# A change to a kernel

A Trainium2 kernel in raw Bass. Each change is traced through the code before it is run; then its result is given, and at the end why.

## The inputs

From the reference program:

~~~python
kernel_name = 'mk_recurrent_d2_jaxref_r8_d9c046'
~~~

The reference program's inputs, by name, type and shape:

~~~text
L0_attn_x: float32 [4, 1024, 128]
L0_attn_Wq: float32 [128, 128]
L0_attn_bq: float32 [128]
L0_attn_Wk: float32 [128, 128]
L0_attn_bk: float32 [128]
L0_attn_Wv: float32 [128, 128]
L0_attn_bv: float32 [128]
L0_attn_Wo: float32 [128, 128]
L0_attn_bo: float32 [128]
L0_attn_rel_table: float32 [255, 8]
L0_ffn_gate_w: float32 [128, 8]
L0_ffn_gate_b: float32 [8]
L0_ffn_expert_w: float32 [8, 128, 128]
L0_ffn_expert_b: float32 [8, 128]
L1_attn_Wq: float32 [128, 128]
L1_attn_Wk: float32 [128, 128]
L1_attn_Wv: float32 [128, 128]
L1_attn_Wo: float32 [128, 128]
L1_attn_lq1: float32 [8]
L1_attn_lk1: float32 [8]
L1_attn_lq2: float32 [8]
L1_attn_lk2: float32 [8]
L1_ffn_router_w: float32 [8, 128]
L1_ffn_w1: float32 [8, 256, 128]
L1_ffn_b1: float32 [8, 256]
L1_ffn_w2: float32 [8, 128, 256]
L1_ffn_b2: float32 [8, 128]
~~~

## The kernel

This version passes the check below. Parts that the changes do not touch are left out, as marked.

~~~python
import concourse.bass as bass
from concourse import mybir
from collections import namedtuple
from contextlib import ExitStack
import numpy as np
F32 = mybir.dt.float32
BF16 = mybir.dt.bfloat16
ALU = mybir.AluOpType
ACT = mybir.ActivationFunctionType
AX = mybir.AxisListType
P = 128
B, S, D = 4, 1024, 128
T = B * S
# ... lines 14 to 16 left out
H = 16
DH = 8
PAIRS = H // 2
NB = S // P
SLOTS = 6
# ... lines 22 to 25 left out
ROWS = SLOTS * DH
HALF = P // 2
KD = HALF + ROWS
KM = ROWS + 3
MAXLEN = 128
# ... lines 31 to 45 left out
QR = 4
NR = 2
def position_table_rows(rel):
# ... lines 49 to 51 left out
    for a in range(2):
        rows = rel[np.clip(HALF * a + MAXLEN - 1 - v - late, 0, 2 * MAXLEN - 2)].T
        out[HALF * a:HALF * a + ROWS] = np.tile(rows, (SLOTS, 1))
# ... lines 55 to 60 left out
Step = namedtuple("Step", "kind u jb part n k need first last before room", defaults=(None,) * 10)
def block_order(layer, u):
    k = u % NB
    return k if layer == 0 else (NB - 1 - k // 2 if k % 2 == 0 else k // 2)
def is_near(layer, ib, jb):
    return layer == 0 and abs(ib - jb) <= 1
# ... lines 67 to 77 stand in the diff
     "nsub": (4.61, -1.79), "nexp": (3.27, -0.96), "exp": (1.05, 0.77), "av": (3.46, 2.63),
     "out": (3.47, -1.8)},
    {"max": (-0.8, 0.88), "mrow": (-1.23, -3.79), "msplit": (-0.49, -0.06), "exp": (1.26, 0.87),
     "av": (1.88, 0.48), "out": (-1.53, -0)}]
NEAR_BY, STAY = (274, 309), (0.03, 0.4)
class Task:
    def __init__(self, engine, step, cost, after, aim, slot_of=None):
        self.engine, self.step, self.cost, self.after, self.aim, self.slot_of = engine, step, cost, after, aim, slot_of
        self.end, self.open, self.then = None, 0, []
def attention_tasks(layer):
    tasks, aim, far_list = {}, AIM[layer], []
    seen, told = COST["seen"], COST["told"]
    def add(engine, step, cost, after, share=0., aimed=None, slot_of=None):
        at, width = aim[aimed or step.kind]
        key = (engine, step.kind, step.u, step.jb, step.part)
        tasks[key] = Task(engine, step, cost, [(k, t) for k, t in after if k is not None], step.u + at + width * share, slot_of)
        return key
# ... lines 95 to 101 stand in the diff
        ib = block_order(layer, u)
        keys = NB if layer == 0 else ib + 1
        fars = [jb for jb in range(keys) if not is_near(layer, ib, jb)]
        nears = [jb for jb in range(keys) if is_near(layer, ib, jb)]
        loaded = [(last("ocopy", u - QR), COST["q_in"])]
        copies, maxima, taken = {}, [], []
        if layer == 0:
# ... lines 109 to 115 left out
            chain = last("maxt", u - 1)
            for c in range(CH):
                for k, jb in enumerate(nears[1:]):
                    final = jb == nears[-1]
                    chain = add("dve", Step("nmax", u, jb, c, first=k == 0, last=final), COST["nlast" if final else "nmax"],
                                [(copies[jb, c], told), (copies[nears[0], c], told), (chain, 0)], c / 2 + k / 4)
            for i, (jb, c) in enumerate((jb, c) for jb in fars for c in range(2)):
# ... lines 123 to 129 stand in the diff
            for seg, (j0, j1) in enumerate(far_keys(ib)):
                if j1 > j0:
                    g = min(4, 512 // (j1 - j0))
# ... lines 133 to 156 stand in the diff
        for k, jb in enumerate(nears):
            order.insert(min(len(order), 2 + 2 * k), jb)
        values = []
        for k, jb in enumerate(order):
            after = [(last("ocopy", u - 1), told)]
            if jb in fars:
# ... lines 163 to 169 stand in the diff
                    done.setdefault(("first", u), made)
                after.append((far_list[-1] if far_list else None, 0))
            value = add("pe", Step("av", u, jb), COST["av"], after + [(exps[jb, c], told) for c in range(2)], k / len(order))
# ... lines 173 to 175 left out
            done["av", u, jb - ib] = value
# ... lines 177 to 189 left out
def attention_plan(layer):
    tasks = attention_tasks(layer)
    for t in tasks.values():
        for k, _ in t.after:
            tasks[k].then.append(t)
            t.open += 1
    plan = {e: [] for e in ("pe", "act", "dve", "pool", "sp")}
    free, ready = dict.fromkeys(plan, 0), {e: [t for t in tasks.values() if t.engine == e and t.open == 0] for e in plan}
    shape, slots, holder, queue = "rows", [0] * SLOTS2, {}, {"act": [], "dve": []}
# ... lines 199 to 201 left out
    while any(ready.values()):
        choice = None
        for e in plan:
# ... lines 205 to 211 stand in the diff
                    at = max(at, min(idle))
                if t.slot_of and queue[e][0] != t.slot_of:
                    continue
                if e == "pe" and t.step.kind in ("mrow", "oback", "oturn"):
                    if misc_held:
                        continue
                    at = max(at, misc_free)
# ... lines 219 to 225 stand in the diff
                    choice = at, t
        at, t = choice
# ... lines 228 to 239 stand in the diff
                queue["dve" if it.kind in ("max", "maxt") else "act"].append(key)
                it = it._replace(n=n)
            misc_held |= it.kind in ("mrow", "oback", "oturn")
        t.end = free[e] = at + cost
        if t.slot_of:
# ... lines 245 to 251 stand in the diff
        for v in t.then:
            v.open -= 1
            if v.open == 0:
                ready[v.engine].append(v)
    return numbered(layer, plan)
def numbered(layer, plan):
    made, users, count = {}, [None] * SLOTS2, {"dve": 0, "act": 0, "far": 0, "misc": 0, "av": 0}
    firsts, lasts = {}, {}
    for e in ("pe", "dve"):
        for it in plan[e]:
            firsts.setdefault((e, it.kind, it.u), it)
            lasts[e, it.kind, it.u] = it
    for n, it in enumerate(x for x in plan["pool"] if x.kind == "nsub"):
        made["nsub", it.u, it.jb, it.part] = n
    for n, it in enumerate(x for x in plan["act"] if x.kind == "nexp"):
        made["nexp", it.u, it.jb, it.part] = n
    def total(kind, u, jb=None):
        return max(v for k, v in made.items() if k[:2] == (kind, u) and jb in (None, k[2]))
# ... lines 270 to 276 stand in the diff
            made[it.kind, it.u, it.jb, it.part] = count[side]
            count[side] += 1
            if it.kind == "exp":
                if it.part == 0:
                    made["far", it.u, it.jb, None] = count["far"]
                    count["far"] += 1
                it = it._replace(need=made["far", it.u, it.jb, None])
        elif it.kind == "av":
            near = is_near(layer, block_order(layer, it.u), it.jb)
            it = it._replace(need=total("nexp" if near else "exp", it.u, it.jb), k=count["av"],
                             n=None if near else made["far", it.u, it.jb, None], **edge)
            made["av", it.u, it.jb, None] = count["av"]
            if not near:
                made["left", it.n] = count["av"]
            count["av"] += 1
        elif it.kind in ("mrow", "oback", "oturn"):
            it = it._replace(k=count["misc"])
            count["misc"] += 1
# ... lines 295 to 308 stand in the diff
            it = it._replace(need=total("av", it.u))
        act.append(it)
    dve = []
    for it in plan["dve"]:
        if it.kind in ("max", "maxt"):
            it = it._replace(k=made[it.kind, it.u, it.jb, it.part], first=firsts["dve", it.kind, it.u] == it,
                             last=lasts["dve", it.kind, it.u] == it)
        elif it.kind == "nmax":
            start = max(0, block_order(0, it.u) - 1)
            it = it._replace(need=max(made["near", it.u, jb, it.part] for jb in ((start, it.jb) if it.first else (it.jb,))))
# ... lines 319 to 330 stand in the diff
        def sb(name, shape, dt=F32):
            return ctx.enter_context(nc.sbuf_tensor(name, shape, dt))
        def sem(name):
            return ctx.enter_context(nc.semaphore(name))
        def dram(name, shape, dt=F32):
            return nc.dram_tensor(name, shape, dt, kind="Internal").ap()
        bank = ctx.enter_context(nc.psum_tensor("bank", [P, 8, 512], F32))
        eye = sb("eye", [P, P])
        eye_b = sb("eye_b", [P, P], BF16)
        mask_b = sb("mask_b", [P, 2, P], BF16)
        rank = sb("rank", [P, GT, E])
        levels = sb("levels", [KD, 2])
        rel_t = sb("rel_t", [KD, YW], BF16)
        col = sb("col", [P, 5])
        bk2 = sb("bk2", [P, 2])
# ... lines 346 to 352 stand in the diff
        lam_s = sb("lam_s", [P, 4])
        w = {}
        for layer in range(2):
            w["o", layer] = sb(f"wo{layer}", [P, P])
        gate_w = [sb("gate_w0", [P, E]), sb("gate_w1", [P, E])]
        out_b = [sb("out_b0", [E, P]), sb("out_b1", [E, P])]
        KS = sb("KS", [P, 2, 2, PAIRS, S], BF16)
        QS = sb("QS", [P, QR, PAIRS, 2, P], BF16)
        QN = sb("QN", [KD, NR, PAIRS, HALF, 2, 2], BF16)
        QP = sb("QP", [KD, NR, HALF, H, 2], BF16)
        VV = sb("VV", [P, 2, NB, 168])
        newton = sb("newton", [P, 8])
# ... lines 365 to 370 stand in the diff
        setup_done = sem("setup_done")
        lam_exp = sem("lam_exp")
        lam_sum = sem("lam_sum")
        setup = ctx.enter_context(ExitStack())
        def setup_sb(name, shape, dt=F32):
            return setup.enter_context(nc.sbuf_tensor(name, shape, dt))
# ... lines 377 to 389 left out
        with nc.Block() as block:
            @block.sync
            def _(sp):
                for dst, src in loads:
                    sp.dma_start(dst, src).then_inc(weights_in, 16)
            @block.gpsimd
            def _(pool):
                pool.memset(QN[:, :, :, :, :, :].bitcast(F32), 0.0)
# ... lines 398 to 409 stand in the diff
            def _(dve):
                dve.memset(KS[:, 0, :, :, :].bitcast(F32), TWO_ONES)
# ... lines 412 to 433 left out
            def _(act):
# ... lines 435 to 458 left out
        def token_stage(layer, x_src, stage):
# ... lines 460 to 462 left out
            v_ones = sem(n + "v_ones")
            def local(name, shape, dt=F32):
                return stage.enter_context(nc.sbuf_tensor(f"{n}{name}", shape, dt))
# ... lines 466 to 489 left out
            x_in, x_free = sem(n + "x_in"), sem(n + "x_free")
            xn_ready, xt_psum, xt_ready = sem(n + "xn_ready"), sem(n + "xt_psum"), sem(n + "xt_ready")
            proj_psum, proj_used = sem(n + "proj_psum"), sem(n + "proj_used")
            f_ready, p1_ready, r_ready, p2_ready = (sem(n + s) for s in ("f_ready", "p1_ready", "r_ready", "p2_ready"))
            parts_ready, v_ready, qk_stored, v_stored = (sem(n + s) for s in ("parts_ready", "v_ready", "qk_stored", "v_stored"))
            logits_psum, c_ready, ct_psum, ct_ready, bias_psum, bias_used = (
                sem(n + s) for s in ("logits_psum", "c_ready", "ct_psum", "ct_ready", "bias_psum", "bias_used"))
            diff_ready, lean_ready = sem(n + "diff_ready"), sem(n + "lean_ready")
            hid_psum, hid_ready = sem(n + "hid_psum"), sem(n + "hid_ready")
            y_psum, y_used = sem(n + "y_psum"), sem(n + "y_used")
            acc_ready, ge_ready, g_ready, g_stored = (sem(n + s) for s in ("acc_ready", "ge_ready", "g_ready", "g_stored"))
            expert_in, proj_in = sem(n + "expert_in"), sem(n + "proj_in")
# ... lines 502 to 531 left out
            with nc.Block() as block:
                @block.gpsimd
                def _(pool):
                    pool.dma_start(X[:, :, :], x_v[0]).then_inc(x_in, 16)
                    pool.memset(VA[:, :, :, VD:VD + 1], 1.0).then_inc(v_ones, 1)
                    def parts(f):
                        pool.wait_ge(p1_ready, f + 1)
                        pool.tensor_tensor(FR[:, 0:streams, :], FQ[:, 0:streams, :], PARTS[:, 0, 0:streams, :],
                                           ALU.subtract).then_inc(r_ready, 1)
                        pool.wait_ge(p2_ready, f + 1)
                        pool.tensor_tensor(PARTS[:, 2, 0:streams, :], FR[:, 0:streams, :], PARTS[:, 1, 0:streams, :],
                                           ALU.subtract).then_inc(parts_ready, 1)
# ... lines 544 to 550 left out
                def _(sp):
                    def store_v(f):
                        sp.wait_ge(v_ready, f + 1)
                        sp.dma_start(v_v[f], VA[:, :, :, :].rearrange("p t h d -> p t (h d)")).then_inc(v_stored, 16)
                    def store_qk(b, c):
                        f, span = 2 * b + c, slice(c * GROUP, (c + 1) * GROUP)
                        sp.wait_ge(parts_ready, f + 1)
                        for s in range(streams):
                            for part, s0, ns, step in (QRUNS if s == 0 else KRUNS):
                                for hh in range(2):
                                    half = PARTS[hh * HALF:(hh + 1) * HALF, part, s, :]
                                    sp.dma_start(qk_dram[s][b][hh, s0:s0 + step * (ns - 1) + 1:step, :, :, span].rearrange("s d p t -> (d p) s t"),
                                                 half[:, None, :].broadcast_to([HALF, ns, GROUP])).then_inc(qk_stored, 16)
                    def store_gate(f):
                        sp.wait_ge(g_ready, f + 1)
                        sp.dma_start(g_v[f], G[:, :, :]).then_inc(g_stored, 16)
                    for name in "qkv":
                        sp.dma_start(w[name, layer][:, :], ins[f"W{name}{layer}"]).then_inc(proj_in, 16)
                    for to, src in expert_loads:
                        sp.dma_start(to, src).then_inc(expert_in, 16)
                    sp.wait_ge(v_ones, 1)
# ... lines 572 to 581 left out
                    sp.wait_ge(v_stored, 16 * GROUPS + 1)
                    sp.wait_ge(qk_stored, 96 * streams * GROUPS + 1)
                    sp.wait_ge(g_stored, 16 * GROUPS + 1)
                @block.scalar
                def _(act):
                    if layer == 0:
                        act.wait_ge(setup_done, 2)
                    def body(kind, f, p, k):
# ... lines 590 to 596 left out
                        if kind == "gate":
# ... lines 598 to 601 left out
                            else:
                                act.activation(GE[:, :, :], ACC[:, p, :, :], ACT.Tanh, scale=0.5)
                                act.activation(HA[:, :, :], ACC[:, p, :, :], ACT.Copy, scale=0.5).then_inc(ge_ready, 1)
                        if kind == "front" and k == 1:
                            act.wait_ge(xt_psum, f + 1)
                            act.activation(XT[:, p, :], bank[:, SMALL, :], ACT.Copy).then_inc(xt_ready, 1)
# ... lines 608 to 617 left out
                        if kind == "front" and k == 3:
                            act.wait_ge(qk_stored, f * 96 * streams + 1)
                            act.wait_ge(f_ready, f + 1)
                            act.activation(PARTS[:, 0, 0:streams, :], FQ[:, 0:streams, :], ACT.Copy).then_inc(p1_ready, 1)
                        if kind == "front" and k == 4 and layer == 1:
                            act.wait_ge(diff_ready, f + 1)
                            act.activation(lean[:, :], MX[:, 2, :], ACT.Tanh, scale=0.5).then_inc(lean_ready, 1)
                        if kind == "front" and k == 6:
                            act.wait_ge(ct_psum, f + 1)
                            act.activation(CT[:, :], bank[0:E, SMALL, :], ACT.Copy).then_inc(ct_ready, 1)
                        if kind == "front" and k == 7:
                            act.wait_ge(r_ready, f + 1)
                            act.activation(PARTS[:, 1, 0:streams, :], FR[:, 0:streams, :], ACT.Copy).then_inc(p2_ready, 1)
# ... lines 631 to 635 left out
                def _(pe):
# ... lines 637 to 703 left out
                def _(dve):
# ... lines 705 to 761 left out
                    def route(f, p):
# ... lines 763 to 773 left out
                        else:
# ... lines 775 to 777 left out
                            dve.tensor_tensor(MX[:, 2, :], MX[:, 1, :], MX[:, 0, :], ALU.subtract).then_inc(diff_ready, 1)
# ... lines 779 to 814 left out
        def attention_stage(layer, x_src, dst, stage):
            plan = attention_plan(layer)
            n = f"a{layer}_"
            def local(name, shape, dt=F32):
                return stage.enter_context(nc.sbuf_tensor(f"{n}{name}", shape, dt))
            EX = local("EX", [P, ER[layer], H, P])
            if layer == 0:
                SN = local("SN", [P, 2, 3, CH, CQ * H * 2])
                MB = local("MB", [P, H, P])
                PN = local("PN", [P, CQ * H * 2])
                PM = local("PM", [P, H, P])
            else:
                M3 = local("M3", [P, H, 3])
                ON = local("ON", [P, H, 2 * DH])
                OD = local("OD", [P, PAIRS, 2 * DH])
                OQ = local("OQ", [P, PAIRS, 2 * DH])
                SS = local("SS", [P, PAIRS])
                RS = local("RS", [P, PAIRS])
# ... lines 833 to 839 stand in the diff
            OT = local("OT", [P, P])
            XG = local("XG", [P, 2, 2, P])
            XO = local("XO", [P, 2, P])
            kv_in = [sem(n + f"kv_in{i}") for i in range(2)]
            q_in = [sem(n + f"q_in{i}") for i in range(QR)]
            m_in = [sem(n + f"m_in{i}") for i in range(QR)]
            max_psum, max_used = sem(n + "max_psum"), sem(n + "max_used")
            perm_done, pm_ready = sem(n + "perm_done"), sem(n + "pm_ready")
            m_ready, m_psum, m_split = sem(n + "m_ready"), sem(n + "m_psum"), sem(n + "m_split")
            act_psum, act_done, av_done = sem(n + "act_psum"), sem(n + "act_done"), sem(n + "av_done")
            nsub_done, nexp_done, m_copied = sem(n + "nsub_done"), sem(n + "nexp_done"), sem(n + "m_copied")
            o_copied, ob_psum, o_normed, ot_psum, ot_ready, s_psum = (
# ... lines 852 to 857 stand in the diff
            VD = DH * (1 + layer)
            VH = H if layer == 0 else PAIRS
# ... lines 860 to 864 left out
            AV, MISC = 2 * SLOTS2, 2 * SLOTS2 + 1
# ... lines 866 to 869 left out
            def near(u, jb):
# ... lines 871 to 877 left out
            def as_banks(a, half):
                return a[:, 8 * half:8 * half + 8, :].rearrange("p (k hh) i -> p hh k i", hh=2)
# ... lines 880 to 898 left out
            def far_scores(pe, it, rows):
# ... lines 900 to 906 left out
                if masked:
                    for hh in range(2):
                        last = pe.matmul(bank[:, 2 * it.n + hh, :].rearrange("p (h i) -> p h i", h=4), eye_b[:, :],
                                         mask_b[:, 1:2, :].broadcast_to([P, 4, P]), start=False, stop=True,
                                         skip_group_check=True)
                return last
            def row_scores(pe, it):
                seg, p0, g, j0, width = it.part
                for k in range(g):
                    for hh in range(2):
                        rows = slice(hh * HALF, hh * HALF + ROWS)
# ... lines 918 to 920 left out
                if seg == 0:
                    for hh in range(2):
                        last = pe.matmul(bank[:, 2 * it.n + hh, :].rearrange("p (h j) -> p h j", h=4), eye_b[:, :],
                                         mask_b[:, 0:1, :].broadcast_to([P, 4, P]), start=False, stop=True,
                                         skip_group_check=True)
                return last
            with nc.Block() as block:
                @block.sync
                def _(sp):
                    def load_q(u):
                        r, i0 = u % QR, block_of(u) * P
                        for half in range(2):
                            for hh in range(2):
                                if layer == 0 or hh == half:
                                    src = qk_dram[0][u // NB][hh].rearrange("s d p t -> (s d) p t")
                                    sp.dma_start(QS[half * HALF:half * HALF + ROWS, r, :, hh, :], src[:, :, i0:i0 + P]).then_inc(q_in[r], 16)
                    def load_kv(b):
# ... lines 938 to 942 left out
                        sp.dma_start(VV[:, b % 2, :, 0:VH * (VD + 1)], v_v[b]).then_inc(kv_in[b % 2], 16)
# ... lines 944 to 948 left out
                    for it in plan["sp"]:
                        u = it.u
                        if it.kind == "msplit":
                            sp.wait_ge(m_split, u + 1)
                            for hh in range(2):
                                for k in range(3):
# ... lines 955 to 960 stand in the diff
                                load_q(u + QR)
                            if u % NB == NB - 1 and u // NB + 2 < B:
                                load_kv(u // NB + 2)
                        if it.kind == "final":
                            sp.wait_ge(final_done, u + 1)
                            if layer == 0:
                                sp.dma_start(dst.rearrange("(u p) d -> u p d", p=P)[row_of(u)], XO[:, u % 2, :])\
                                  .then_inc(stored[u % 2], 16)
                            else:
                                natural = dst.rearrange("(u a i) d -> u i a d", a=2, i=HALF)[row_of(u)]
                                sp.dma_start(natural, XO[:, u % 2, :]).then_inc(stored[u % 2], 16)
                    for r in range(2):
                        sp.wait_ge(stored[r], 16 * UNITS // 2)
                @block.gpsimd
                def _(pool):
# ... lines 976 to 983 left out
                    for it in plan["pool"]:
                        u = it.u
                        if it.kind == "perm":
                            r, q = u % NR, u % QR
                            pool.wait_ge(q_in[q], QD * (u // QR + 1))
                            if u >= NR:
                                pool.wait_ge(act_psum, it.need + 1)
                            for a in range(2):
                                rows = slice(a * HALF, a * HALF + ROWS)
                                pool.tensor_copy(QN[rows, r, :, :, a, :], QS[rows, q, :, a, :].rearrange("k p (q b) -> k p q b", b=2))
                                last = pool.tensor_copy(QP[rows, r, :, :, a],
                                                        QS[rows, q, :, :, :].rearrange("k p h (q b) -> k q (p h) b", b=2)[:, :, :, a])
                                if a == 0:
                                    pool.drain()
# ... lines 998 to 1017 stand in the diff
                            pool.tensor_tensor(OD[:, :, :], both[:, :, 0, :], both[:, :, 1, :], ALU.add)
                            pool.drain()
                            pool.tensor_tensor(OQ[:, :, :], OD[:, :, :], OD[:, :, :], ALU.mult)
# ... lines 1021 to 1031 left out
                            pool.tensor_tensor(OF[:, :].rearrange("p (h d) -> p h d", d=VD), OD[:, :, :],
                                              RS[:, :, None].broadcast_to([P, PAIRS, VD]), ALU.mult)\
                               .then_inc(o_normed, 1)
                        elif it.kind == "final" and u + 2 < UNITS:
                            load_xg(u + 2)
                @block.scalar
# ... lines 1038 to 1053 stand in the diff
                            act.activation(as_banks(EX[:, it.need % ER[layer]], part), by_head, ACT.Exp, scale=SCALE).then_inc(act_done, 1)
                        elif kind == "nexp":
                            act.wait_ge(nsub_done, it.need + 1)
                            sn = near_buffer(u, jb)[:, part, :]
                            act.activation(sn, sn, ACT.Exp, scale=SCALE).then_inc(nexp_done, 1)
                        elif kind == "ocopy":
                            act.wait_ge(av_done, it.need + 1)
                            if u:
                                act.wait_ge(ob_psum, u)
# ... lines 1063 to 1071 stand in the diff
                            act.wait_ge(ot_psum, u + 1)
                            act.activation(OT[:, :], bank[:, MISC, 0:P], ACT.Copy).then_inc(ot_ready, 1)
                @block.tensor
                def _(pe):
                    def slot_free(it):
                        if it.before is not None:
                            side, k = it.before
                            pe.wait_ge(max_used if side == "dve" else act_done, k + 1)
                    units, batches = set(), set()
# ... lines 1081 to 1087 stand in the diff
                                batches.add(u // NB)
                                pe.wait_ge(kv_in[u // NB % 2], KVD * (u // NB // 2 + 1))
                            if u not in units:
                                units.add(u)
                                pe.wait_ge(q_in[r], QD * (u // QR + 1))
                        if kind == "max" and layer == 0:
                            far_scores(pe, it, ROWS).then_inc(max_psum, 1)
                        elif kind == "near":
                            pe.wait_ge(perm_done, u + 1)
                            near_scores(pe, it).then_inc(act_psum, 1)
                        elif kind == "max":
                            row_scores(pe, it).then_inc(max_psum, 1)
                        elif kind == "maxt":
                            pe.wait_ge(pm_ready, u + 1)
                            for k in range(8):
                                last = pe.transpose(bank[:, 2 * it.n + k // 4, k % 4 * P:(k % 4 + 1) * P], PM[:, 8 * part + k, :], eye[:, :])
                            last.then_inc(max_psum, 1)
                        elif kind == "mrow":
                            if it.k:
# ... lines 1107 to 1123 stand in the diff
                                pe.wait_ge(nexp_done, it.need + 1)
                            else:
                                pe.wait_ge(act_done, it.need + 1)
                            if it.first and u:
                                pe.wait_ge(o_copied, u)
                            for h in range(H):
# ... lines 1130 to 1138 left out
                        elif kind == "oback":
                            if it.k:
                                pe.wait_ge(misc_used, it.k)
# ... lines 1142 to 1145 left out
                        elif kind == "oturn":
                            if it.k:
                                pe.wait_ge(misc_used, it.k)
                            pe.wait_ge(o_normed, u + 1)
                            pe.transpose(bank[:, MISC, 0:P], OF[:, :], eye[:, :]).then_inc(ot_psum, 1)
# ... lines 1151 to 1158 left out
                def _(dve):
                    fresh = set()
                    for it in plan["dve"]:
                        kind, u, jb, part = it.kind, it.u, it.jb, it.part
                        if kind in ("max", "maxt"):
                            dve.wait_ge(max_psum, it.k + 1)
                            mb = slot_banks(it)
                        if kind == "max" and layer == 0:
# ... lines 1167 to 1171 left out
                            dve.tensor_tensor(pm, mb.rearrange("p hh (k i) -> p hh k i", k=4), pm, ALU.max).then_inc(max_used, 1)
# ... lines 1173 to 1175 left out
                        elif kind == "nmax":
                            dve.wait_ge(act_done, it.need + 1)
                            before = near_buffer(u, jb - 1)[:, part, :] if it.first else PN[:, :]
                            if it.last:
                                dve.tensor_tensor(as_near(PM, part), near_view(near_buffer(u, jb)[:, part, :]), near_view(before), ALU.max)
                            else:
# ... lines 1182 to 1187 stand in the diff
                                dve.drain()
                                dve.sem_inc(m_ready, 1)
                        elif kind == "max":
                            seg, p0, g, j0, width = part
                            if it.first and u >= 2:
                                dve.wait_ge(m_psum, u - 1)
                            segs = 1 + sum(j > i for i, j in far_keys(block_of(u)))
                            target = M[:, u % 2, :] if segs == 1 else M3[:, :, seg]
                            dve.tensor_reduce(target.rearrange("p (hh k) -> p hh k", hh=2)[:, :, p0:p0 + g],
                                              mb[:, :, 0:g * width].rearrange("p hh (k j) -> p hh k j", k=g),
                                              AX.X, ALU.max).then_inc(max_used, 1)
                            if it.last:
                                dve.drain()
                                if segs > 1:
# ... lines 1202 to 1219 stand in the diff
                            dve.reciprocal(RC[:, :], o[:, :, VD])
                            dve.drain()
                            if layer == 0:
                                dve.tensor_tensor(OF[:, :].rearrange("p (h d) -> p h d", d=VD), o[:, :, 0:VD],
                                                  RC[:, :, None].broadcast_to([P, H, VD]), ALU.mult)\
                                   .then_inc(misc_used, 1)
                                dve.drain()
                                dve.sem_inc(o_normed, 1)
                            else:
# ... lines 1229 to 1231 left out
                                dve.tensor_tensor(ON[:, :, :], o[:, :, 0:VD], RC[:, :, None].broadcast_to([P, H, VD]),
                                                  ALU.mult).then_inc(misc_used, 1)
                                dve.drain()
                                dve.sem_inc(on_ready, 1)
                        elif kind == "final":
# ... lines 1237 to 1241 left out
                            dve.tensor_tensor(XO[:, r, :], bank[:, MISC, P:2 * P], XG[:, r, 1, :], ALU.mult)\
                               .then_inc(misc_used, 1)
# ... lines 1244 to 1246 left out
        for layer, (src, dst) in enumerate(((xf, x_mid), (x_mid, out))):
# ... lines 1248 to 1251 left out
def kernel(L0_attn_x, L0_attn_Wq, L0_attn_bq, L0_attn_Wk, L0_attn_bk, L0_attn_Wv, L0_attn_bv, L0_attn_Wo, L0_attn_bo,
# ... lines 1253 to 1257 left out
    def rows(a):
# ... lines 1259 to 1294 left out
~~~

## The check

Each version is built for the chip and then run in the instruction-level simulator with its race detector on. The run must end, and the outputs must be finite and agree with the reference within bounds. A version can fail by a data race, a semaphore race, a deadlock, NaN or inf, wrong values, a read of memory that it has not written, or a refusal by the build. The simulator fills memory that was never written with NaN and refuses most reads of bytes that still belong to an earlier tile.

## Change 1, to the kernel above

~~~diff
--- before.py
+++ after.py
@@ -67,11 +67,12 @@
 def far_keys(ib):
     width = ib * P
     return [(0, width)] if width <= 512 else [(0, 512), (512, width)]
-COST = {"far": 264, "near": 1270, "maxt": 880, "mb": 230, "av": 870, "mrow": 110, "oback": 440, "oturn": 110, "oproj": 430,
-        "mask": 450, "switch": 150, "evict": 1028, "nexp": 1068, "ocopy": 600, "oturned": 277, "mcopy": 277,
+COST = {"far": 264, "near": 1270, "maxt": 880, "mstore": 400, "mb": 700, "av": 870, "mrow": 110, "oback": 440, "oturn": 110, "oproj": 430,
+        "mask": 450, "evict": 1028, "nexp": 1068, "ocopy": 600, "oturned": 277, "mcopy": 277,
         "take": 1221, "nmax": 1225, "nlast": 2100, "split": 1300, "onorm": (613, 1056), "final": 750,
-        "nsub": 2645, "perm": 6480, "orms": 8540, "rows": 4000, "seen": 310, "told": 80, "rows_in": 2100, "q_in": 5700}
-SHAPE = {"max": "rows", "exp": "rows", "mb": "rows", "near": "all", "av": "columns"}
+        "nsub": 2645, "perm": 6480, "orms": 8540, "rows": 4000, "seen": 310, "told": 80, "rows_in": 2100, "mb_in": 4000, "q_in": 5700}
+SHAPE = {"max": "rows", "exp": "rows", "av": "columns"}
+SWITCH = {"rows": {"columns": 115, "all": 120}, "columns": {"rows": 175, "all": 180}, "all": {"rows": 90, "columns": 90}}
 AIM = [
     {"perm": (1.63, -2.74), "near": (-0.45, 0.3), "nmax": (0.36, -1.17), "max": (-0.04, 0.61),
      "maxt": (0.44, 0.13), "mrow": (-1.4, 5.87), "msplit": (-1.46, 1.23), "mb": (-2.61, -1.71),
@@ -95,7 +96,7 @@
     def ring(step, cost, taker, taken, after, share, taker_after=()):
         made = add("pe", step, cost, list(after) + [(k, 0) for k, _ in taker_after if step.kind != "exp"], share)
         return made, add(taker, step, taken, [(made, seen)] + list(taker_after), share, slot_of=made)
-    done, split_by = {}, "dve" if layer == 0 else "pool"
+    done = {}
     def last(name, u):
         return done.get((name, u))
     for u in range(UNITS):
@@ -123,7 +124,7 @@
                 maxima.append(ring(Step("max", u, jb, c), COST["far"], "dve", COST["take"], loaded, i / 12, [(chain, 0)]))
             for c in range(2):
                 taken.append(ring(Step("maxt", u, None, c), COST["maxt"], "dve", COST["take"],
-                                  [(k, told + 60) for _, k in maxima], c / 2, [(last("msplit", u - 2), 0)])[1])
+                                  [(k, told + 60) for _, k in maxima], c / 2, [(last("mrow", u - 2), seen)])[1])
             done["maxt", u] = taken[-1]
         else:
             m = [Step("max", u, ib, (0, p0, 4, ib * P, P)) for p0 in (0, 4)]
@@ -133,24 +134,22 @@
                     m += [Step("max", u, None, (1 + seg, p0, g, j0, j1 - j0)) for p0 in range(0, PAIRS, g)]
             for i, step in enumerate(m):
                 columns = 2 * step.part[2] * step.part[4]
-                cost = columns * 0.258 + (COST["mask"] + COST["switch"] if step.jb == ib else 0)
+                cost = columns * 0.258 + (COST["mask"] + SWITCH["rows"]["all"] if step.jb == ib else 0)
                 taken.append(ring(step, cost, "dve", columns * 1.035 + 160, loaded, i / len(m), [(last("mrow", u - 2), seen)])[1])
         ready = told + 60 + (300 if layer else 0)
         done["mrow", u] = add("pe", Step("mrow", u), COST["mrow"], [(k, ready) for k in taken] + [(last("first", u - 2), 0)])
-        if layer == 0:
-            split = add("dve", Step("msplit", u), COST["split"], [(done["mrow", u], seen)])
-        else:
-            split = add("act", Step("mcopy", u), COST["mcopy"], [(done["mrow", u], seen), (last("msplit", u - 1), told)], aimed="msplit")
-            split = add("pool", Step("msplit", u), COST["split"], [(split, told)])
-        done["msplit", u] = split
-        rows = [(add("sp", Step("msplit", u), COST["rows"], [(split, told)]), COST["rows_in"])]
+        copied = add("act", Step("mcopy", u), COST["mcopy"], [(done["mrow", u], seen), (last("msplit", u - 2), told),
+                                                              (last("mstore", u - 2), COST["rows_in"])], aimed="msplit")
+        done["msplit", u] = add("pool", Step("msplit", u), COST["split"], [(copied, told)])
+        rows = [(add("sp", Step("msplit", u), COST["rows"], [(done["msplit", u], told)]), COST["rows_in"])]
         exps = {}
         if layer == 0:
-            mb = [ring(Step("mb", u, None, c), COST["mb"], "act", COST["evict"], rows, c / 2,
-                       [(k, told) for k in done.get(("nsub", u - 1), [])]) for c in range(2)]
-            done["first", u] = mb[0][0]
+            done["mstore", u] = add("sp", Step("mstore", u), COST["mstore"], [(copied, told), (last("mb", u - 2), COST["mb_in"])],
+                                    aimed="msplit")
+            done["mb", u] = add("sp", Step("mb", u), COST["mb"], [(done["mstore", u], COST["rows_in"])]
+                                + [(k, told) for k in done.get(("nsub", u - 1), [])])
             for i, (jb, c) in enumerate((jb, c) for jb in nears for c in range(CH)):
-                sub = add("pool", Step("nsub", u, jb, c), COST["nsub"], [(k, told) for _, k in mb], i / 6)
+                sub = add("pool", Step("nsub", u, jb, c), COST["nsub"], [(done["mb", u], COST["mb_in"])], i / 6)
                 done.setdefault(("nsub", u), []).append(sub)
                 exps[jb, c] = add("act", Step("nexp", u, jb, c), COST["nexp"], [(sub, told)], i / 6)
         order = list(fars)
@@ -163,7 +162,7 @@
                 g = len(far_list)
                 room = [(far_list[g - ER[layer]], seen)] if g >= ER[layer] else []
                 for c in range(2):
-                    cost = COST["far"] + (COST["mask"] + COST["switch"] if layer == 1 and jb == ib else 0)
+                    cost = COST["far"] + (COST["mask"] + SWITCH["rows"]["all"] if layer == 1 and jb == ib else 0)
                     made, exps[jb, c] = ring(Step("exp", u, jb, c), cost, "act", COST["evict"], rows + [(last("exp", 0), 0)],
                                              k / len(order), room)
                     done["exp", 0] = made
@@ -205,7 +204,7 @@
             open_steps = []
             for t in ready[e]:
                 at = start(t)
-                if e == "pe" and t.step.kind in ("max", "maxt", "near", "mb", "exp"):
+                if e == "pe" and t.step.kind in ("max", "maxt", "near", "exp"):
                     idle = [x for n, x in enumerate(slots) if n not in holder.values()]
                     if not idle:
                         continue
@@ -219,7 +218,7 @@
                 open_steps.append((at, t))
             if open_steps:
                 first = min(at for at, _ in open_steps)
-                stay = [STAY[layer] * (e == "pe" and SHAPE.get(t.step.kind, "turn") == shape) for _, t in open_steps]
+                stay = [STAY[layer] * (e == "pe" and SHAPE.get(t.step.kind, "all") == shape) for _, t in open_steps]
                 aim, at, _, t = min((t.aim - s, at, n, t) for n, ((at, t), s) in enumerate(zip(open_steps, stay))
                                     if at <= first + NEAR_BY[layer])
                 if choice is None or at < choice[0]:
@@ -228,12 +227,12 @@
         e, it = t.engine, t.step
         cost = t.cost
         if e == "pe":
-            wanted = SHAPE.get(it.kind, "turn")
-            cost += COST["switch"] * (wanted != shape)
+            wanted = SHAPE.get(it.kind, "all")
+            cost += SWITCH[shape].get(wanted, 0)
             shape = wanted
             if layer == 1 and it.jb == block_order(1, it.u) and it.kind in ("max", "exp"):
                 shape = "all"
-            if it.kind in ("max", "maxt", "near", "mb", "exp"):
+            if it.kind in ("max", "maxt", "near", "exp"):
                 n = min((x, n) for n, x in enumerate(slots) if n not in holder.values())[1]
                 key = ("pe", it.kind, it.u, it.jb, it.part)
                 holder[key] = n
@@ -245,7 +244,7 @@
             it = it._replace(n=holder.pop(t.slot_of))
             slots[it.n] = t.end + COST["told"]
             queue[e].pop(0)
-        if it.kind in ("mcopy", "onorm") or (e == "dve" and it.kind in ("msplit", "final")):
+        if it.kind in ("mcopy", "onorm") or (e == "dve" and it.kind == "final"):
             misc_held, misc_free = False, t.end + COST["told"]
         plan[e].append(it)
         ready[e].remove(t)
@@ -270,7 +269,7 @@
     pe = []
     for it in plan["pe"]:
         edge = {"first": firsts["pe", it.kind, it.u] == it, "last": lasts["pe", it.kind, it.u] == it}
-        if it.kind in ("max", "maxt", "near", "mb", "exp"):
+        if it.kind in ("max", "maxt", "near", "exp"):
             side = "dve" if it.kind in ("max", "maxt") else "act"
             it = it._replace(k=count[side], before=users[it.n])
             users[it.n] = side, count[side]
@@ -295,14 +294,12 @@
         pe.append(it)
     act = []
     for it in plan["act"]:
-        if it.kind in ("near", "mb", "exp"):
+        if it.kind in ("near", "exp"):
             it = it._replace(k=made[it.kind, it.u, it.jb, it.part])
         if it.kind == "exp":
             it = it._replace(need=made["far", it.u, it.jb, None])
             if it.need >= ER[layer]:
                 it = it._replace(room=made["left", it.need - ER[layer]] + 1)
-        elif it.kind == "mb" and it.u:
-            it = it._replace(room=total("nsub", it.u - 1) + 1)
         elif it.kind == "nexp":
             it = it._replace(need=made["nsub", it.u, it.jb, it.part])
         elif it.kind == "ocopy":
@@ -319,12 +316,11 @@
         dve.append(it)
     pool = []
     for it in plan["pool"]:
-        if it.kind == "nsub":
-            it = it._replace(need=total("mb", it.u))
-        elif it.kind == "perm" and it.u >= NR:
+        if it.kind == "perm" and it.u >= NR:
             it = it._replace(need=total("near", it.u - NR))
         pool.append(it)
-    return {"pe": pe, "act": act, "dve": dve, "pool": pool, "sp": plan["sp"]}
+    sp = [it._replace(room=total("nsub", it.u - 1) + 1) if it.kind == "mb" and it.u else it for it in plan["sp"]]
+    return {"pe": pe, "act": act, "dve": dve, "pool": pool, "sp": sp}
 def build(nc, ins, out):
     ctx = ExitStack()
     with ctx:
@@ -346,7 +342,6 @@
         bv = sb("bv", [P, D])
         bo = sb("bo", [1, D])
         ones_row = sb("ones_row", [1, P])
-        add3 = sb("add3", [P, P], BF16)
         gate_b = sb("gate_b", [P, E])
         lam_in = sb("lam_in", [P, 4, DH])
         lam_w = sb("lam_w", [P, 2, DH])
@@ -365,6 +360,7 @@
         x_mid = dram("x_mid", (T, D))
         g_dram = dram("g_dram", (T, D))
         qk_dram = dram("qk_dram", (3, B, 2, SLOTS, DH, PAIRS, S), BF16)
+        m_dram = dram("m_dram", (2, H * P))
         v_dram = [dram("v_dram0", (T, H * (DH + 1))), dram("v_dram1", (T, PAIRS * (2 * DH + 1)))]
         weights_in = sem("weights_in")
         waited = sem("waited")
@@ -398,12 +394,6 @@
                 pool.memset(QP[:, :, :, :, :].bitcast(F32), 0.0)
                 pool.memset(KS[:, 1, :, :, :].bitcast(F32), TWO_ONES)
                 pool.memset(ones_row[:, :], 1.0)
-                pool.memset(add3[:, :], 1.0)
-                pool.drain()
-                for hh in range(2):
-                    pool.memset(add3[hh * HALF:hh * HALF + 32, :], 0.0)
-                    pool.memset(add3[hh * HALF + 32:hh * HALF + ROWS, :], 0.0)
-                pool.drain()
                 pool.memset(VV[:, :, :, :], 0.0).then_inc(setup_done, 1)
                 pool.drain()
             @block.vector
@@ -833,7 +823,8 @@
                 rms_tmp = local("rms_tmp", [P, PAIRS])
             M = local("M", [P, 2, H])
             MP = local("MP", [H, 2, 3, P], BF16)
-            MR = local("MR", [H, P])
+            MR = local("MR", [H, 2, P])
+            MS = local("MS", [H, P])
             OS = local("OS", [P, 512])
             RC = local("RC", [P, H])
             OF = local("OF", [P, P])
@@ -852,6 +843,7 @@
                 sem(n + s) for s in ("o_copied", "ob_psum", "o_normed", "ot_psum", "ot_ready", "s_psum"))
             misc_used = sem(n + "misc_used")
             on_ready = sem(n + "on_ready")
+            m_stored, mb_in = sem(n + "m_stored"), sem(n + "mb_in")
             xg_in = [sem(n + f"xg_in{i}") for i in range(2)]
             final_done = sem(n + "final_done")
             stored = [sem(n + f"stored{i}") for i in range(2)]
@@ -955,6 +947,17 @@
                                     row = hh * HALF + ROWS + k
                                     sp.dma_start(QS[row:row + 1, u % QR, :, hh, :], MP[hh * PAIRS:(hh + 1) * PAIRS, u % 2, k, :])\
                                       .then_inc(m_in[u % QR], 16)
+                        if it.kind == "mstore":
+                            sp.wait_ge(m_copied, u + 1)
+                            if u >= 2:
+                                sp.wait_ge(mb_in, 16 * (u - 1))
+                            sp.dma_start(m_dram[u % 2].rearrange("(k hh i) -> hh k i", hh=2, i=P), MR[:, u % 2, :]).then_inc(m_stored, 16)
+                        if it.kind == "mb":
+                            sp.wait_ge(m_stored, 16 * (u + 1))
+                            if u:
+                                sp.wait_ge(nsub_done, it.room)
+                            sp.dma_start(MB[:, :, :].rearrange("p h i -> p (h i)"), m_dram[u % 2:u % 2 + 1, :].broadcast_to([P, H * P]))\
+                              .then_inc(mb_in, 16)
                         if it.kind == "ocopy":
                             sp.wait_ge(o_copied, u + 1)
                             if u + QR < UNITS:
@@ -998,20 +1001,20 @@
                             last.then_inc(perm_done, 1)
                             pool.drain()
                         elif it.kind == "nsub":
-                            pool.wait_ge(act_done, it.need + 1)
+                            pool.wait_ge(mb_in, 16 * (u + 1))
                             sn = near_buffer(u, it.jb)[:, it.part, :]
                             pool.tensor_tensor(near_view(sn), near_view(sn), as_near(MB[:, :, :], it.part), ALU.add)\
                                 .then_inc(nsub_done, 1)
                         elif it.kind == "msplit":
                             mp = MP[:, u % 2, :, :]
                             pool.wait_ge(m_copied, u + 1)
-                            pool.tensor_copy(mp[:, 0], MR[:, :])
+                            pool.tensor_copy(mp[:, 0], MR[:, u % 2, :])
                             pool.drain()
-                            pool.tensor_tensor(MR[:, :], MR[:, :], mp[:, 0], ALU.subtract)
+                            pool.tensor_tensor(MS[:, :], MR[:, u % 2, :], mp[:, 0], ALU.subtract)
                             pool.drain()
-                            pool.tensor_copy(mp[:, 1], MR[:, :])
+                            pool.tensor_copy(mp[:, 1], MS[:, :])
                             pool.drain()
-                            pool.tensor_tensor(mp[:, 2], MR[:, :], mp[:, 1], ALU.subtract).then_inc(m_split, 1)
+                            pool.tensor_tensor(mp[:, 2], MS[:, :], mp[:, 1], ALU.subtract).then_inc(m_split, 1)
                         elif it.kind == "orms":
                             pool.wait_ge(on_ready, u + 1)
                             both = ON[:, :, :].rearrange("p (a two) d -> p a two d", two=2)
@@ -1038,16 +1041,12 @@
                 def _(act):
                     for it in plan["act"]:
                         kind, u, jb, part = it.kind, it.u, it.jb, it.part
-                        if kind in ("near", "mb", "exp"):
+                        if kind in ("near", "exp"):
                             act.wait_ge(act_psum, it.k + 1)
                             src = slot_banks(it)
                             by_head = src.rearrange("p hh (k i) -> p hh k i", k=4)
                         if kind == "near":
                             act.activation(near_buffer(u, jb)[:, part, :], src.rearrange("p b c -> p (b c)"), ACT.Copy).then_inc(act_done, 1)
-                        elif kind == "mb":
-                            if it.room:
-                                act.wait_ge(nsub_done, it.room)
-                            act.activation(as_banks(MB, part), by_head, ACT.Copy).then_inc(act_done, 1)
                         elif kind == "exp":
                             if it.room:
                                 act.wait_ge(av_done, it.room)
@@ -1063,9 +1062,11 @@
                             act.activation(OS[:, :], bank[:, AV, :], ACT.Copy).then_inc(o_copied, 1)
                         elif kind == "mcopy":
                             act.wait_ge(m_psum, u + 1)
-                            if u:
-                                act.wait_ge(m_split, u)
-                            act.activation(MR[:, :], bank[0:H, MISC, 0:P], ACT.Copy, scale=-1.0).then_inc(misc_used, 1)
+                            if u >= 2:
+                                act.wait_ge(m_split, u - 1)
+                                if layer == 0:
+                                    act.wait_ge(m_stored, 16 * (u - 1))
+                            act.activation(MR[:, u % 2, :], bank[0:H, MISC, 0:P], ACT.Copy, scale=-1.0).then_inc(misc_used, 1)
                             act.drain()
                             act.sem_inc(m_copied, 1)
                         elif kind == "oturned":
@@ -1081,7 +1082,7 @@
                     for it in plan["pe"]:
                         kind, u, jb, part = it.kind, it.u, it.jb, it.part
                         r = u % QR
-                        if kind in ("max", "maxt", "near", "mb", "exp"):
+                        if kind in ("max", "maxt", "near", "exp"):
                             slot_free(it)
                         if kind in ("max", "near"):
                             if u // NB not in batches:
@@ -1107,17 +1108,8 @@
                                 pe.wait_ge(misc_used, it.k)
                             pe.wait_ge(m_ready, u + 1)
                             pe.transpose(bank[0:H, MISC, 0:P], M[:, u % 2, :], eye[:, :]).then_inc(m_psum, 1)
-                        elif kind == "mb":
+                        elif kind == "exp":
                             pe.wait_ge(m_in[r], 96 * (u // QR + 1))
-                            for k in range(4):
-                                for hh in range(2):
-                                    rows = slice(hh * HALF, hh * HALF + KM)
-                                    last = pe.matmul(bank[:, 2 * it.n + hh, k * P:(k + 1) * P], add3[rows, :],
-                                                     QS[rows, r, 4 * part + k, hh, :], start=k == 0, stop=True, skip_group_check=True)
-                            last.then_inc(act_psum, 1)
-                        elif kind == "exp":
-                            if layer == 1:
-                                pe.wait_ge(m_in[r], 96 * (u // QR + 1))
                             far_scores(pe, it, KM).then_inc(act_psum, 1)
                         elif kind == "av":
                             if near(u, jb):
@@ -1182,6 +1174,8 @@
                                 dve.tensor_tensor(PN[:, :], near_buffer(u, jb)[:, part, :], before, ALU.max)
                             dve.drain()
                         elif kind == "maxt":
+                            if it.first and u >= 2:
+                                dve.wait_ge(m_psum, u - 1)
                             dve.tensor_reduce(M[:, u % 2, :].rearrange("p (hh k) -> p k hh", hh=2)[:, 4 * part:4 * part + 4, :],
                                               mb.rearrange("p b (k hh j) -> p (b k) hh j", k=2, hh=2), AX.X, ALU.max).then_inc(max_used, 1)
                             if it.last:
@@ -1202,18 +1196,6 @@
                                     dve.tensor_reduce(M[:, u % 2, :], M3[:, :, 0:segs], AX.X, ALU.max)
                                     dve.drain()
                                 dve.sem_inc(m_ready, 1)
-                        elif kind == "msplit":
-                            mp = MP[:, u % 2, :, :]
-                            mt = bank[0:H, MISC, 0:P]
-                            dve.wait_ge(m_psum, u + 1)
-                            dve.tensor_scalar(mp[:, 0], mt, -1.0, None, ALU.mult)
-                            dve.drain()
-                            dve.scalar_tensor_tensor(MR[:, :], mt, -1.0, mp[:, 0], ALU.mult, ALU.subtract)\
-                               .then_inc(misc_used, 1)
-                            dve.drain()
-                            dve.tensor_copy(mp[:, 1], MR[:, :])
-                            dve.drain()
-                            dve.tensor_tensor(mp[:, 2], MR[:, :], mp[:, 1], ALU.subtract).then_inc(m_split, 1)
                         elif kind == "onorm":
                             o = bank[:, MISC, :].rearrange("p (h d) -> p h d", d=32)
                             dve.wait_ge(ob_psum, u + 1)
~~~

### Trace

1. The diff, in order.
- COST/SHAPE/SWITCH: planner costs only; "mstore", "mb_in" added, "switch" becomes a table.
- `done = {}`: `split_by` dropped.
- maxt tasks: depend on `last("mrow", u - 2)` instead of msplit.
- mrow/mcopy/msplit: both layers now use ACT mcopy and Pool msplit; SP gains mstore and mb for layer 0; nsub depends on mb.
- exp cost, slot-kind lists, shapes, MISC release: "mb" leaves the PE ring; DVE msplit leaves.
- numbered(): the `room` of mb moves from ACT to SP; `need` of nsub goes.
- Buffers: `add3` removed; `m_dram` (2, 2048) added; MR becomes [16, 2, 128]; MS [16, 128] added.
- Semaphores: `m_stored`, `mb_in` added.
- SP: two new branches. Pool: nsub wait, msplit through MS. ACT: mb gone, mcopy waits changed. PE: mb gone, exp always waits `m_in`. DVE: maxt wait added, msplit gone.

2. Planner lookups. `SWITCH[shape].get(wanted, 0)`: shapes are "rows", "columns", "all", all keys of the table; the start is "rows". `COST["switch"]` has no printed user left. `total("nsub", it.u - 1)` runs after `made` is filled from the pool plan. `done.get(("nsub", u - 1), [])` is a list of keys; at u=0 it is empty. `done["first", u]` was set by mb for layer 0; now `done.setdefault(("first", u), made)` sets it from the first far exp. Layer 0 always has far blocks: 8 minus 2 or 3 leaves 5 or 6. Closed.

3. mcopy and MR. ACT waits `m_psum >= u+1`, and for u>=2 `m_split >= u-1` and `m_stored >= 16*(u-1)`. At u=2: m_split>=1 (msplit 0 done) and m_stored>=16 (mstore 0 done), so both readers of MR[:, 0] are finished. At u=31: m_split>=30 and m_stored>=480, units 0 to 29. Plan dependencies match: `last("msplit", u - 2)`, `last("mstore", u - 2)`. Layer 1 has no mstore and its wait is skipped by `if layer == 0`.

4. MISC bank. mrow writes `bank[0:H, MISC, 0:P]`; mcopy reads it and increments `misc_used`, once per mrow as DVE did before. The planner releases MISC on "mcopy". The next PE user waits `misc_used >= it.k`, so increments by ACT and DVE come one at a time. `act.drain()` precedes `act.sem_inc(m_copied, 1)`. PSUM is read by ACT, which the Trainium skill allows. Closed.

5. msplit on Pool. Steps: mp0 = MR, drain, MS = MR - mp0, drain, mp1 = MS, drain, mp2 = MS - mp1 with `m_split`. MR is no longer overwritten, so the mstore DMA and Pool both only read it. Operands are all SBUF. Can msplit u overwrite MP[u%2] while the row DMAs of u-2 still read it? mrow u is planned after the first exp of u-2, and that exp runs `pe.wait_ge(m_in[r], 96 * (u // QR + 1))`, so m_in of u-2 is complete before mrow u, m_psum, mcopy, msplit. Closed by the exp wait, now unconditional.

6. M. DVE maxt u writes M[:, u%2]; the reader two units back is mrow u-2. The old DVE msplit wait on m_psum went away. The new `if it.first and u >= 2: dve.wait_ge(m_psum, u - 1)` covers units 0 to u-2; at u=2 it needs 1. `first` is set for maxt in numbered(). Closed.

7. Layout of the store. M columns are `(hh k)`, so MR rows are hh*8+k. The destination is `m_dram[u % 2].rearrange("(k hh i) -> hh k i", hh=2, i=P)`, shape [2, 8, 128] against source [16, 128]: 2048 elements on both sides. Is the unequal shape refused? The QS row DMA pairs [1, 8, 128] with [8, 128] in the passing version, so differing ranks are accepted. The SBUF side keeps one partition dim, so the Trainium skill's warning about later partition steps does not apply. MB then gets head 2k+hh, the order `as_banks` uses ("(k hh)"). MB holds -max in fp32, where the old one was the sum of three bf16 parts of -max; the value added in nsub agrees. Closed.

8. MB and m_dram hazards. mb u waits `nsub_done >= room`, the highest nsub index of u-1 plus 1, so no earlier reader of MB remains. nsub u waits `mb_in >= 16*(u+1)`; mb u+1 cannot be issued until nsub u has finished, so only mb u can supply that count. mstore u waits `mb_in >= 16*(u-1)`, so mb u-2 has read m_dram[u%2]. Closed.

9. nsub lost its `act_done` wait. Are SN's ACT copy and DVE's reads still ordered before its write? Chain: near copy, `act_done`, nmax, PM, maxt, `m_ready`, mrow, `m_psum`, mcopy, `m_copied`, mstore, `m_stored`, mb, `mb_in`, nsub. Each nmax waits for its blocks, including the first one. Closed transitively.

10. `m_stored` is one semaphore for a two-slot ring. The Trainium skill's DMA page warns that two DMAs in flight sharing a semaphore can satisfy a wait meant for one. Can SP run mstore u, mstore u+1, mb u? Then both waits for 16*(u+1) would be ambiguous. The order mstore u, mb u, mstore u+1 is safe, since mb u waits out mstore u on SP itself.
Only mb u's dependence on nsub u-1 could hold it back. mstore u+1 follows maxt u+1, hence near u+1. SN has two unit buffers, so near u+1 reuses those of u-1, whose av must follow nexp and nsub of u-1. The reuse lines (109 to 115) are left out, though `done["av", u, jb - ib]` shows the key by which they can refer to it.

11. Edges of that argument. With ib=0 at u+1 (u=7), u-1 is block 6 with offsets -1, 0, +1, while u+1 uses offsets 0 and +1; offset -1 may go unchecked. That is up to two nsubs, 5290 planned units if CH is 2. After the needed avs, near tasks, evictions, nmax (2100 for the last ones), two maxt with takes (1221 each), mrow and mcopy must follow, clearly longer. The mirrored edge, block 5 to 7, leaves offset +1, whose nsub has the lowest aim of its unit and tends to go first. At the start mb 0 has no nsub dependency: it follows mstore 0 by about 2100, before maxt 1 can finish. mb also has the lower aim on SP. So the plan should place mb u before mstore u+1 everywhere, though this is an estimate rather than a printed wait.

12. Deadlock. Every new wait has a plan dependency, among them mstore on mcopy u and mb u-2, mb on mstore u and nsub u-1, nsub on mb u, maxt on mrow u-2. Each engine follows one global topological order, so these dependencies form no cycle. SP blocking on nsub u-1 sits in that order too.

13. Removals and space. `add3` has no printed user after PE's mb went; the Pool memset still increments `setup_done`. Per partition MR grows 512 B, MS adds 512 B, add3 frees 256 B: 768 B net. The full total cannot be formed because ER and other sizes are left out.

14. Weighing. No printed line gives a certain fault. The riskiest new access is the m_dram round trip under the single `m_stored`; it is closed by `sp.wait_ge(m_stored, 16 * (u + 1))` in mb, provided SP reaches mb u before mstore u+1, which SN's two-unit reuse makes likely. If that order broke, a semaphore race would be met first. The forecast is a pass.

Verdict before the run: it passes the check (chance of passing: 74 in 100).

### Result

The version passed the check.

## Why change 1 passed

A near version produced NaN or inf:

~~~text
NonfiniteError: dt.float32@a0_SN_set+5120:[[12288, 128], [1, 1024]]_acted has 292 nonfinite elements, 0.2227783203125%
~~~

From that version to this one:

~~~diff
--- before.py
+++ after.py
@@ -952,5 +952,5 @@
                             if u >= 2:
                                 sp.wait_ge(mb_in, 16 * (u - 1))
-                            sp.dma_start(m_dram[u % 2].rearrange("(h i) -> h i", h=H), MR[:, u % 2, :]).then_inc(m_stored, 16)
+                            sp.dma_start(m_dram[u % 2].rearrange("(k hh i) -> hh k i", hh=2, i=P), MR[:, u % 2, :]).then_inc(m_stored, 16)
                         if it.kind == "mb":
                             sp.wait_ge(m_stored, 16 * (u + 1))
~~~

MB must hold minus the row maximum of each head in the order `nsub` reads. Two printed lines fix that order. The `maxt` reduce writes M with columns `"p (hh k) -> p k hh"`, so after the transpose MR row 8·hh+k belongs to pair k, half hh. The removed eviction filled MB through `as_banks`, whose `"p (k hh) i -> p hh k i"` puts that head in slot 2k+hh. The store now makes the permutation: `m_dram[u % 2].rearrange("(k hh i) -> hh k i", hh=2, i=P)`.

The near version differs only there: `"(h i) -> h i"` copies rows in order. Slot 1 then gets row 1, the maximum of slot 2's head; only slots 0 and 15 stay right. `nsub` adds minus a foreign maximum, and the `nexp` step `act.activation(sn, sn, ACT.Exp, scale=SCALE)` likely overflows where a score far exceeds it. The message fits: 292 of 128·1024 = 131072 elements of `a0_SN_set`, after an activation, are nonfinite.

The rule comes from the code: a DRAM round trip must keep the head order its reader assumes. The message names the buffer but not the cause. This is an indexing fault, so a chip would likely compute the same.

The trace in hindsight. Step 7 decided it: it derived row hh*8+k and slot 2k+hh, and matched the store to `as_banks`. The near version confirms that this line carries the result. Step 14 named the `m_dram` round trip as the riskiest access, but for its single `m_stored`; that is a separate risk, not the one shown to break.

Steps 10 and 11 rested on left-out SN reuse lines and on planner costs; the pass settles, for the simulator only, that `mb` and the next `mstore` met no semaphore race. The chip stays not run. Step 7's slot order for `as_near` was taken from `as_banks`, since `as_near` is not printed; the pass supports it.

To carry over. When an on-chip path that permutes heads is replaced by a store and reload through DRAM, write out the row index of the producer and the slot index of the reader, and check that the access pattern maps one to the other.
